# A change to a kernel

A Trainium2 kernel in Tile. Each change is traced through the code before it is run; then its result is given, and at the end why.

## The inputs

From the reference program:

~~~python
kernel_name = 'mk_conv_attn_hybrid_d2_conv_nhwc384_2615e8'
~~~

The reference program's inputs, by name, type and shape:

~~~text
x: float32 [4, 32, 32, 384]
L0_conv_w_q: float32 [384, 384]
L0_conv_b_q: float32 [384]
L0_conv_w_off0: float32 [3, 3, 64, 384]
L0_conv_b_off0: float32 [384]
L0_conv_ln_g: float32 [384]
L0_conv_ln_b: float32 [384]
L0_conv_w_offp: float32 [64, 2]
L0_conv_w_k: float32 [384, 384]
L0_conv_b_k: float32 [384]
L0_conv_w_v: float32 [384, 384]
L0_conv_b_v: float32 [384]
L0_conv_w_out: float32 [384, 384]
L0_conv_b_out: float32 [384]
L0_conv_rpe: float32 [63, 63, 6]
L1_attn_qkv_w: float32 [384, 1152]
L1_attn_qkv_b: float32 [1152]
L1_attn_proj_w: float32 [384, 384]
L1_attn_proj_b: float32 [384]
L1_attn_lambda_k1: float32 [12, 32]
L1_attn_lambda_v1: float32 [12, 32]
L1_attn_lambda_k2: float32 [12, 32]
L1_attn_lambda_v2: float32 [12, 32]
L1_ffn_gate_w: float32 [384, 4]
L1_ffn_gate_b: float32 [4]
L1_ffn_w1: float32 [4, 384, 1536]
L1_ffn_b1: float32 [4, 1536]
L1_ffn_w2: float32 [4, 1536, 384]
L1_ffn_b2: float32 [4, 384]
~~~

## The kernel

This version passes the check below. Parts that the changes do not touch are left out, as marked.

~~~python
import math
from contextlib import ExitStack
import numpy as np
import concourse.bass as bass
import concourse.tile as tile
from concourse import mybir
from concourse.masks import make_identity
from concourse._compat import with_exitstack
F32 = mybir.dt.float32
I32 = mybir.dt.int32
AF = mybir.ActivationFunctionType
ALU = mybir.AluOpType
AX = mybir.AxisListType
PSUM = bass.MemoryType.PSUM
DRAM = bass.MemoryType.DRAM
P = 128
B, HI, WI, NC = 4, 32, 32, 384
N = HI * WI
NB = N // P
CK = NC // P
G, GC = 6, 64
WP = WI + 2
NPIX = (HI + 1) * WP
# ... lines 24 to 76 left out
class Plan:
    LAG = 0.15
    def __init__(self, **bufs):
        self.bufs = bufs
        self.steps = []
    def step(self, name, engine, cost, rank, run, needs=(), takes=(), gives=(), lag=0.0, after=0.0, put=0.0):
        own = name[:-1] if isinstance(name, tuple) else name
        rank += SHIFT.get(group(name, engine), 0.0)
        takes, gives = ([t if isinstance(t, tuple) else (t, own) for t in g] for g in (takes, gives))
        self.steps.append((name, engine, cost, rank, run, list(needs), takes, gives, lag, after, put))
# ... lines 87 to 94 left out
    def emit(self, begin):
# ... lines 96 to 100 left out
        while any(left.values()):
# ... lines 102 to 111 left out
            name, e, cost, _, run, _, takes, gives, lag, _, put = best
# ... lines 113 to 115 left out
            for b, key in takes:
                held[b].append(key)
            for got in gives:
# ... lines 119 to 124 left out
def bc(ap, axis, n):
    dims = [list(d) for d in ap.ap]
    dims.insert(axis, [0, n])
    return bass.AP(ap.tensor, ap.offset, dims)
@with_exitstack
def body(
    ctx: ExitStack,
# ... lines 132 to 137 left out
):
    nc = tc.nc
    ctx.enter_context(nc.allow_non_contiguous_dma(reason="images and small vectors"))
    dram = ctx.enter_context(tc.tile_pool(name="dram", bufs=1, space=DRAM))
    const = ctx.enter_context(tc.tile_pool(name="const", bufs=1))
# ... lines 143 to 145 left out
    ident = const.tile([P, P], F32, tag="ident", name="ident")
    make_identity(nc, ident)
    ones = const.tile([P, P], F32, tag="ones", name="ones")
    nc.vector.memset(ones, 1.0)
    BK, BV, BQ, BO = CK, 2 * CK, 3 * CK, 4 * CK
    B1 = BO + G
    NROW = B1 + E_N * HC
    cols = const.tile([P, NROW], F32, tag="cols", name="cols")
# ... lines 154 to 159 stand in the diff
        for e in range(2):
            r0 = (2 * f + e) * 32
            nc.gpsimd.memset(pick[r0 : r0 + 1, f : f + 1], 1.0)
    token = ab.tile([P, 2], F32, tag="token", name="token")
    nc.gpsimd.memset(token, 0.0)
    widx = [ab.tile([P, NB, G], I32, tag=f"widx{b}", name=f"widx{b}") for b in range(B)]
    q_d = [dram.tile([CK, P, N], F32, tag=f"q_d{b}", name=f"q_d{b}") for b in range(B)]
    k_d = [dram.tile([CK, P, N], F32, tag=f"k_d{b}", name=f"k_d{b}") for b in range(B)]
    v_d = [dram.tile([N, NC], F32, tag=f"v_d{b}", name=f"v_d{b}") for b in range(B)]
    img = [dram.tile([G * NPIX, 2 * GC], F32, tag=f"img{b}", name=f"img{b}") for b in range(B)]
# ... lines 170 to 176 left out
    def row_bcast(dst, src):
        nc.scalar.dma_start(dst, bc(src, 0, P))
# ... lines 179 to 190 left out
    early_ctx = ExitStack()
    early = early_ctx.enter_context(tc.tile_pool(name="early", bufs=1))
# ... lines 193 to 197 left out
    shifts = [
        [ab.tile([P, CK], F32, tag=f"{n}{b}", name=f"{n}{b}") for n in ("gs", "gt")] for b in range(B)
    ]
    xss = {}
    def turn(pt, b, f, c):
        for j in range(4):
            nc.tensor.transpose(
                pt[:, j * P : (j + 1) * P], xss[b, f][:, j, c * P : (c + 1) * P], ident
# ... lines 206 to 221 left out
    def keys_copy(kt, ps, c):
        nc.scalar.activation(kt, ps, AF.Identity, scale=GC**-0.5, bias=cols[:, BK + c : BK + c + 1])
# ... lines 224 to 239 left out
    with tc.tile_pool(name="a_w", bufs=1) as aw, tc.tile_pool(name="a_1", bufs=1) as a1, tc.tile_pool(
        name="a_2", bufs=2
    ) as a2, tc.tile_pool(name="a_3", bufs=2) as a3, tc.tile_pool(name="a_s", bufs=2) as asm, tc.tile_pool(
        name="a_cv", bufs=1, space=PSUM
    ) as pcv, tc.tile_pool(name="a_mm", bufs=2, space=PSUM) as pmm, tc.tile_pool(
        name="a_tr", bufs=3, space=PSUM
    ) as ptr, tc.tile_pool(name="a_st", bufs=1, space=PSUM) as pst:
        by_hand = ExitStack()
        by_hand.enter_context(
# ... lines 249 to 255 left out
        K4 = NB // 2
        plan = Plan(tr=3, mm=2, cv=2, st=1, xin=3, xT=2, oT=2, o=2, pr=1, ga=4, xs00=1, xs01=1, xs10=1, xs11=1, xsT0=1, xsT1=1, kt=5, mv=3, off=3, w=3, pidx=5, w4=5, vt0=1, vt1=1, vt2=1, sh=1)
# ... lines 258 to 267 left out
        blank = a1.tile([P, K4, NC], F32, tag="pr", name="blank")
# ... lines 269 to 289 left out
        for hf in range(2):
            nc.scalar.dma_start(
                rows[BO : BO + G, hf * GC : (hf + 1) * GC], b_off0.rearrange("(g p) -> g p", p=GC)
            )
        wq = aw.tile([P, CK, NC], F32, tag="wq", name="wq")
        wc = aw.tile([P, 9, CK, GC], F32, tag="wc", name="wc")
        lng = aw.tile([P, NC], F32, tag="lng", name="lng")
        lnb = aw.tile([P, NC], F32, tag="lnb", name="lnb")
        wp = aw.tile([P, GC, 2], F32, tag="wp", name="wp")
# ... lines 299 to 309 left out
        for g in range(G):
            r0 = (g % 2) * GC
            step(
                ("wc", g), "SP", 1.5, 3,
                load(wc[r0 : r0 + GC, :, g // 2, :], w_taps[:, :, g * GC : (g + 1) * GC]),
# ... lines 315 to 317 left out
        def small_loads():
            for dst, src in (
                (lng, bc(ln_g, 0, P)), (lnb, bc(ln_b, 0, P)), (ref, c_ref), (base, c_base),
                (wp.rearrange("p c t -> p (c t)"), bc(w_offp.rearrange("c t -> (c t)"), 0, P)),
            ):
                nc.gpsimd.dma_start(dst, src)
        def small_parts():
            nc.vector.tensor_copy(refs, bc(ref[:, :, :], 2, G))
            for g in range(1, G // 2):
                nc.vector.tensor_copy(base[:, 1, 2 * g : 2 * g + 2], base[:, 1, 0:2])
            nc.vector.tensor_copy(starts, bc(base[:, 1, :], 1, NB))
# ... lines 329 to 331 left out
        step("small", "Pool", 14.0, 0, small_loads)
        step("parts", "DVE", 1.0, 5, small_parts, ["small"])
        def columns():
# ... lines 335 to 338 left out
            nc.vector.tensor_scalar(
                cols[:, BK : BK + CK], cols[:, BK : BK + CK], GC**-0.5, None, ALU.mult
# ... lines 341 to 443 left out
        for b in range(B):
            for f in range(2):
                step(
                    ("x", b, f), "SP", 3.3, (0, 2, 10, 14)[b], (lambda b=b, f=f: load_image(b, f)),
                    takes=[("xin", (b, f))], lag=1.6,
# ... lines 449 to 485 left out
        def group_norm(b):
# ... lines 487 to 533 left out
            edge = asm.tile([G, GC], F32, tag="edge", name=f"edge{b}")
# ... lines 535 to 537 left out
            for e in range(2):
                at = 0 if e == 0 else HI
                nc.sync.dma_start(iv[:, at, :, e, :], bc(edge[:, :], 1, WP))
                for side in (0, WP - 1):
                    nc.sync.dma_start(
                        iv[:, 1 - e : 1 - e + HI, side, e, :], bc(edge[:, :], 1, HI)
# ... lines 544 to 592 left out
        def convolved(b, f, c):
            at = places["cv"] = 1 - places.get("cv", 1)
            ps = [t[:, at, :] for t in pcv_s]
            for t in range(9):
                dy, dx = divmod(t, 3)
                for s in range(2):
                    half = slice(s * GC, (s + 1) * GC)
                    for h in range(2):
                        y0 = 16 * f + 8 * h + dy
                        nc.tensor.matmul(
                            ps[s][h * GC : (h + 1) * GC, :],
# ... lines 604 to 616 left out
            if (b, f) not in os_:
                os_[b, f] = a2.tile([P, K4, NC], F32, tag="o", name=f"o{b}_{f}")
            pt = ptr.tile([P, 2, 2, 2, GC], F32, tag="tr", name=f"pt_o{b}_{f}_{c}")
# ... lines 620 to 626 left out
            for s in range(2):
                nc.scalar.copy(
                    os_[b, f].rearrange("p (h j) c -> p j h c", h=2)[
                        :, :, :, c * P + s * GC : c * P + (s + 1) * GC
# ... lines 631 to 635 left out
        def offsets(b, k0, n):
            f, q0 = divmod(k0, K4)
            o = os_[b, f][:, q0 : q0 + n, :]
            blocks = slice(k0, k0 + n)
            def small(tag, *dims, dt=F32, bufs=3):
                t = asm.tile([P, K4, *dims], dt, tag=tag, bufs=bufs, name=f"{tag}{b}_{k0}")
                return t[:, :n]
            mv = small("omv", 2)
            for k in range(n):
                st = asm.tile([P, 6], F32, tag="bn", name=f"obn{b}_{k0 + k}")
                nc.vector.bn_stats(st, o[:, k, :])
                nc.vector.bn_aggr(mv[:, k, :], st)
            a = small("na")
            nc.vector.tensor_scalar(a, mv[:, :, 1], 0.001, None, ALU.add)
            yield
            r = small("nr")
            nc.scalar.activation(r, a, AF.Sqrt)
            yield
            newton(r, a, small("nt"))
            mr = small("omr")
# ... lines 656 to 662 left out
            nc.vector.tensor_tensor(o, o, bc(lng[:, :], 1, n), ALU.mult)
            yield
            nc.vector.tensor_tensor(o, o, bc(lnb[:, :], 1, n), ALU.add)
# ... lines 666 to 668 left out
            off = small("off", G, 2)
            for t_ in range(2):
                pr = a1.tile([P, K4, NC], F32, tag="pr", name=f"pr{b}_{t_}_{k0}")[:, :n]
                nc.vector.tensor_tensor(
                    pr.rearrange("p k (g c) -> p (k g) c", c=GC),
                    o.rearrange("p k (g c) -> p (k g) c", c=GC),
                    bc(wp[:, :, t_], 1, n * G),
# ... lines 676 to 678 left out
                nc.vector.tensor_reduce(
                    off[:, :, :, t_], pr.rearrange("p k (g c) -> p k g c", c=GC), AX.X, ALU.add
                )
                yield
            nc.scalar.activation(off, off, AF.Tanh)
            yield
            pos = small("pos", G, 2, bufs=9)
            nc.vector.scalar_tensor_tensor(pos, off, HI / 2.0, refs[:, blocks], ALU.mult, ALU.add)
            def floor(dst, src):
                i = small("fl_i", G, 2, dt=I32, bufs=1)
                nc.vector.tensor_copy(i, src)
                nc.vector.tensor_copy(dst, i)
                gt = small("fl_g", G, 2, bufs=1)
                nc.vector.tensor_tensor(gt, dst, src, ALU.is_gt)
                nc.vector.tensor_tensor(dst, dst, gt, ALU.subtract)
            w = small("w", G, 2)
            nc.vector.tensor_scalar(w, pos, 0.5, None, ALU.add)
            fl = small("fl", G, 2)
            floor(fl, w)
            nc.vector.tensor_scalar(fl, fl, 0.0, float(WP - 2), ALU.max, ALU.min)
            ad = small("ad", G, bufs=1)
# ... lines 700 to 706 stand in the diff
            nc.vector.tensor_tensor(w, w, fl, ALU.subtract)
# ... lines 708 to 714 stand in the diff
                        w4[:, :, :, s_, e], (w if s_ else w1_)[:, :, :, 0], (w if e else w1_)[:, :, :, 1],
                        ALU.mult,
                    )
            w4s.update({(b, k0 + k): w4[:, k] for k in range(n)})
            yield
            s = small("s", G, 2, bufs=1)
            nc.vector.tensor_scalar(s, pos, -1.0, 1.0, ALU.mult, ALU.add)
            nc.vector.tensor_scalar(s, s, float(-U_LO), float(F_N - 1 - U_LO), ALU.max, ALU.min)
            fs = small("fs", G, 2, bufs=1)
# ... lines 724 to 730 left out
            ad = small("ad2", G, bufs=1)
# ... lines 732 to 738 left out
        xss.update({
            (b, f): (spare, x0)[b % 2][:, 4 * f : 4 * f + 4, :] for b in range(B) for f in range(2)
        })
        def fetch(b, k):
            ga = a3.tile([P, G, 2, 2 * GC], F32, tag="ga", bufs=4, name=f"ga{b}_{k}")
            for g in range(G):
                nc.gpsimd.indirect_dma_start(
                    out=ga[:, g].rearrange("p s c -> p (s c)"),
                    out_offset=None,
                    in_=img[b][:, :],
                    in_offset=bass.IndirectOffsetOnAxis(
                        ap=pidxs[b, k][:, g : g + 1], axis=0
                    ),
                )
            gas[b, k] = ga
        def sampled(b, k):
            f, k4 = divmod(k, 4)
            ga = gas.pop((b, k))
            v = ga.rearrange("p g s (e c) -> p (g s e) c", c=GC)
            nc.vector.tensor_tensor(
                v, v, bc(w4s[b, k].rearrange("p g s e -> p (g s e)"), 2, GC), ALU.mult
            )
            d = a3.tile([P, G, 2 * GC], F32, tag="d", bufs=1, name=f"d{b}_{k}")
            nc.vector.tensor_tensor(d, ga[:, :, 0, :], ga[:, :, 1, :], ALU.add)
            nc.vector.tensor_tensor(
                xss[b, f][:, k4, :].rearrange("p (g c) -> p g c", c=GC),
                d[:, :, :GC], d[:, :, GC:], ALU.add,
# ... lines 766 to 790 left out
        for b in range(B):
            q_at, c_at, x_at = QUERIES[b], CONV[b], KEYS[b]
            before = QUERIES[b - 1] if b else 0
            for f in range(2):
                for c in every:
                    plan.chain(
                        ("T", b, f, c), channels(b, f, c),
                        [("PE", 0.65, before + 6.0 + f), ("ACT", 0.65, 3), ("DVE", 0.72, 3)],
                        {
                            0: {
                                "takes": ["tr"] + ([("xT", (b, f))] if c == 0 else []),
                                "gives": [("xin", (b, f))] if c == CK - 1 else [], "needs": [("x", b, f)] + ([("T", b, f, 0, 0)] if c else []),
                            },
                            1: {"gives": ["tr"]},
                        },
                    )
            plan.chain(
# ... lines 808 to 814 left out
                {
                    0: {"needs": [("T", b, f, c, 2) for f in range(2) for c in every] + [("grp", 1)]},
                    15: {"lag": 2.5}, 16: {"lag": 3.0},
                    **{i: {"takes": [("st", (b, i))]} for i in (1, 3, 5, 9, 13)},
                    **{i + 1: {"gives": [("st", (b, i))]} for i in (1, 3, 5, 9, 13)},
                },
            )
            for c in every if b == 0 else ():
                plan.chain(
                    ("H", c), next_row(c), [("PE", 0.5, -9), ("ACT", 0.3, 1)],
                    {
                        0: {"takes": ["mm"], "needs": [("S", 0, 12), "wq"]},
                        1: {"gives": ["mm"], "needs": [("cols", 1)]},
                    },
                )
            for f in range(2):
                for c in every:
                    plan.chain(
                        ("Q", b, f, c), queries(b, f, c),
                        [("PE", 2.8, q_at + f if b or f else -10), ("ACT", 1.4, 2), ("SP", 1.2, 5)],
                        {
                            0: {
                                "takes": ["mm"], "gives": [("xT", (b, f))] if c == CK - 1 else [],
                                "needs": [("S", b, 11 + f), "wq"] + ([("H", 2, 0)] if b == 0 and f else []),
                            },
                            1: {
                                "takes": ["kt"], "gives": ["mm"],
# ... lines 842 to 844 left out
                            2: {"gives": ["kt"], "lag": 2.5},
                        },
                    )
            for f in range(2):
                for c in every:
                    plan.chain(
# ... lines 851 to 855 left out
                        {
                            0: {
                                "takes": ["cv"],
# ... lines 859 to 861 left out
                            1: {"takes": ["oT"], "gives": ["cv"]},
                            2: {"takes": ["tr"] + ([("o", (b, f))] if c == 0 else []), "gives": ["oT"],
                                "needs": [("C", b, f, 0, 2)] if c else [],
                            },
                            3: {"gives": ["tr"]},
                        },
                    )
                sizes = (K4 // 2, K4 // 2) if b == f == 0 else (K4,)
                for i, n in enumerate(sizes):
                    k0, r = K4 * f + i * n, n / K4
                    o_done, at = i == len(sizes) - 1, 3 + b + 2 * i - (2 if b == f == 0 else 0)
                    plan.chain(
                        ("N", b, k0), offsets(b, k0, n),
# ... lines 875 to 881 left out
                        {
                            0: {
                                "needs": [("C", b, f, c, 3) for c in every] + ["parts"],
                                "takes": [("mv", (b, k0))],
                            },
                            2: {"gives": [("mv", (b, k0))]},
                            7: {"takes": [("pr", (b, k0, 0)), ("off", (b, k0))]},
                            8: {"gives": [("pr", (b, k0, 0))]},
                            9: {
                                "takes": [("pr", (b, k0, 1))], "gives": [("o", (b, f))] if o_done else [],
# ... lines 892 to 902 stand in the diff
                        ("G", b, k), "Pool", 8.6, 1 + b + 0.01 * k, (lambda b=b, k=k: fetch(b, k)),
                        [("N", b, k0, 12), ("S", b, 16)] + [("rec", b, i) for i in range(2 * G)]
                        + [("G", b - 1, i) for i in range(NB) if b]
                        + [("G", b, i) for i in range(k0) if b == B - 2],
                        takes=[("ga", (b, k))], gives=[("pidx", (b, k0))] if done else [],
                    )
                    step(("L", b, k), "queue", 0.0, 0, lambda: None, [("G", b, k)], lag=2.6)
                    step(
                        ("M", b, k), "DVE", 3.4, 2.2 + b, (lambda b=b, k=k: sampled(b, k)),
                        [("L", b, k), ("N", b, k0, 13)] + ([("M", b, k - 1)] if k % K4 else []),
                        takes=[(f"xs{b % 2}{f}", (b, f))] if k % K4 == 0 else [],
                        gives=[("ga", (b, k))] + ([("w4", (b, k0))] if done else []),
# ... lines 915 to 917 left out
                for c in every:
                    plan.chain(
                        ("X", b, f, c), turned(b, f, c),
                        [("PE", 0.65, x_at + 10 * f - 1), ("ACT", 0.85, 2)],
                        {
                            0: {
                                "takes": ["tr"] + ([(f"xsT{f}", (b, f))] if c == 0 else []),
                                "gives": [(f"xs{b % 2}{f}", (b, f))] if c == CK - 1 else [],
# ... lines 926 to 928 left out
                            1: {"gives": ["tr"]},
# ... lines 930 to 933 left out
                for c in every:
                    plan.chain(
                        ("K", b, f, c), keys(b, f, c),
                        [("PE", 2.8, x_at + 10 * f + (0.5, 1.5, 3.5)[c]), ("ACT", 0.75, 2), ("SP", 1.2, 5)],
                        {
                            0: {"takes": ["mm"], "needs": [("X", b, f, i, 1) for i in every] + ["wk"]},
                            1: {"takes": ["kt"], "gives": ["mm"]}, 2: {"gives": ["kt"], "lag": 2.5},
                        },
                    )
                for k4 in range(4):
                    plan.chain(
                        ("V", b, f, k4), values_(b, f, k4),
                        [("PE", 2.1, x_at + 10 * f + (4.5, 5.5, 7, 8)[k4]), ("ACT", 0.55, 2), ("SP", 0.9, 5)],
                        {
                            0: {
                                "takes": ["mm"], "gives": [(f"xsT{f}", (b, f))] if k4 == 3 else [],
                                "needs": [("X", b, f, i, 1) for i in every] + ["wv"],
                            },
                            1: {"takes": [(f"vt{k4 % 3}", (b, f, k4))], "gives": ["mm"]},
                            2: {"gives": [(f"vt{k4 % 3}", (b, f, k4))], "lag": 2.5},
# ... lines 954 to 956 left out
        by_hand.close()
    def layer_norm(pool, small, x, b, name, tag="ln"):
        mv = small.tile([P, NB, 2], F32, tag="mv", name=f"{name}mv{b}")
        for k in range(NB):
            st = small.tile([P, 6], F32, tag="bn", name=f"{name}bn{b}_{k}")
            nc.vector.bn_stats(st, x[:, k, :])
            nc.vector.bn_aggr(mv[:, k, :], st)
        r = rstd_of(small, mv[:, :, 1], 1e-5, [P, NB], f"{name}r{b}")
# ... lines 965 to 969 left out
            yield k, t
    def load_early():
        nc.sync.dma_start(x0, x1_d[0].rearrange("(k p) c -> p k c", p=P))
        nc.sync.dma_start(qkvw, qkv_w.rearrange("(a p) d -> p a d", p=P))
        nc.sync.dma_start(bkv, bc(qkv_b[NC : 3 * NC], 0, P))
    with tc.tile_pool(name="b_w", bufs=1) as bwp, tc.tile_pool(name="b_qkv", bufs=2) as bq, tc.tile_pool(
        name="b_win", bufs=4
# ... lines 977 to 984 stand in the diff
        bo = bwp.tile([P, NC], F32, tag="bo", name="bo")
        units = [(b, h) for b in range(B) for h in range(G)]
        ao = {}
        heads = {}
        HALF = [slice(e * GC, (e + 1) * GC) for e in range(2)]
        FULL = [slice(f * 512, (f + 1) * 512) for f in range(2)]
        SYNC = mybir.DependencyInfo(mybir.DependencyClass.Sync, mybir.DependencyReason.DATA)
        KP = NB // 2
        NP = KP * len(units)
        def load_qk(u):
            b, h = u
            c, r0 = h // 2, (h % 2) * GC
            q = bq.tile([P, N], F32, tag="q", name=f"q{b}_{h}")
            k = bq.tile([P, NB, GC], F32, tag="k", name=f"k{b}_{h}")
            ks = k_d[b][c][r0 : r0 + GC, :].rearrange("p (a e j) -> p a e j", e=2, j=GC)
            for e in range(2):
                nc.sync.dma_start(q[HALF[e], :], q_d[b][c][r0 : r0 + GC, :])
                nc.sync.dma_start(k[HALF[e]], ks[:, :, 1 - e, :])
            return q, k
        def load_v(i):
            b, h = units[i]
            v = bq.tile([P, NB, GC], F32, tag="v", name=f"v{b}_{h}")
            nc.sync.dma_start(
                v, v_d[b][:, h * GC : (h + 1) * GC].rearrange("(k p) c -> p k c", p=P)
# ... lines 1009 to 1012 left out
        def rows_of(p, e):
            return slice(free_rows(2 * (p % KP) + e), HI)
        wholes = {}
        state = {}
        def fetch_windows(p):
            if p < NP:
                b, h = units[p // KP]
                for e in range(2):
                    nb = 2 * (p % KP) + e
                    win = bwin.tile([P, WROWS * WIN], F32, tag="win", name=f"win{b}_{h}_{nb}")
                    nc.gpsimd.indirect_dma_start(
                        out=win[:, : (WROWS - free_rows(nb)) * WIN],
                        out_offset=None,
                        in_=tables[h // 2][:, :],
# ... lines 1027 to 1032 stand in the diff
        def upper(p, e):
            if p < NP:
                whole = bt.tile([P, HI, WIN], F32, tag="t", name=f"t{p}_{e}")
                z = rows_of(p, e).start
                if z:
                    nc.gpsimd.memset(whole[:, :z, :], 0.0)
                t, wholes[p, e] = whole[:, rows_of(p, e), :], whole
                n = t.shape[1] * WIN
# ... lines 1041 to 1045 left out
        def lower(p, e):
            if p < NP:
                tf = ts[p, e].rearrange("p y x -> p (y x)")
                state["gate"] = nc.vector.scalar_tensor_tensor(
# ... lines 1050 to 1056 left out
        def lower_beside(p, e):
            if p < NP:
# ... lines 1059 to 1062 left out
                tc.add_manual_dep(i_.ins, state["gate"].ins.name, SYNC, reason="beside the readings of PSUM")
        def left(p, e):
            if p < NP:
                o = bo_.tile([P, GC], F32, tag="o", bufs=4, name=f"o{p}_{e}")
                nc.scalar.activation(o, twice, AF.Copy, scale=weight(p, e, 2))
                os_[p, e] = o
        def scores(p, step):
            if p >= NP:
                return
            i, kp = divmod(p, KP)
            if step == 0:
                if kp == 0 and i:
                    qk[i] = load_qk(units[i])
                pss[p] = bps.tile([P, 2, N], F32, tag="s", name=f"ps{p}")
# ... lines 1077 to 1080 left out
            for f in range(2):
                at = slice(FULL[f].start + (free_rows(2 * kp + d) * WI if f == 0 else 0), FULL[f].stop)
                z = free_rows(2 * kp + e) * WI if f == 0 else 0
                for q_at in ([slice(0, z), slice(z, 512)] if z and step else [FULL[f]]):
                    for r in range(2):
                        made.append(nc.tensor.matmul(
                            ps[HALF[1 - r], e, q_at], k[HALF[r], 2 * kp + e, :], q[HALF[r], q_at],
# ... lines 1088 to 1122 left out
        def running(p):
            if p < NP:
                i, kp = divmod(p, KP)
                if kp == 1:
                    ms[i] = bm.tile([P, 2, N], F32, tag="m", bufs=1, name=f"m{i}")
                if kp:
                    nc.vector.tensor_tensor(ms[i], Ss[p - 1] if kp == 1 else ms[i], Ss[p], ALU.max)
                if kp == KP - 1:
                    nc.vector.tensor_tensor(ms[i][:, 0, :], ms[i][:, 0, :], ms[i][:, 1, :], ALU.max)
        def highest(i, part):
            if i >= len(units):
                return
            if part == 0:
                pm = bps.tile([P, NB, P], F32, tag="x", name=f"pm{i}")
# ... lines 1137 to 1144 left out
        def spread(i, part):
            if not 0 <= i < len(units):
                return
            if part == 0:
                col = nms.pop(i)
                pb = bps.tile([P, N], F32, tag="x", name=f"pb{i}")
                for j in range(NB):
                    a = col[:, j : j + 1]
                    nc.tensor.transpose(
                        pb[:, j * P : (j + 1) * P],
                        bass.AP(a.tensor, a.offset, [list(a.ap[0]), [0, P]]),
# ... lines 1156 to 1163 left out
        def minus(p):
            if 0 <= p < NP:
                cols_ = slice(0, own.get(p, N))
                at_ = Ss[p][:, :, cols_]
                state["gate"] = nc.vector.tensor_tensor(at_, at_, bc(pbss[p // KP][:, cols_], 1, 2), ALU.add)
        def minus_rest(p):
            if 0 <= p < NP and p % KP:
                own[p] = c_ = N - (288 if toadd and p % KP == KP - 1 else 448)
                at_ = Ss[p][:, :, c_:]
                i_ = nc.gpsimd.tensor_tensor(at_, at_, bc(pbss[p // KP][:, c_:], 1, 2), ALU.add)
                tc.add_manual_dep(i_.ins, state["gate"].ins.name, SYNC, reason="beside the readings of PSUM")
# ... lines 1175 to 1177 left out
        def values(p, part, blocks=range(2)):
            if not 0 <= p < NP:
                return
            i, kp = divmod(p, KP)
            if kp == 0 and part == 0:
                pos[i] = [bps.tile([P, 512], F32, tag=f"o{g}", name=f"po{i}_{g}") for g in range(2)]
            first, last = kp == 0, kp == KP - 1
            for e in blocks:
                for f in range(2):
                    if part == 0:
                        nc.tensor.matmul(
                            pos[i][0][HALF[f], :],
                            vs[i][:, 2 * kp + e, :],
# ... lines 1191 to 1203 left out
            if part == 1:
                del Ss[p]
        def out_of(p):
            i, kp = divmod(p, KP)
            if 0 <= p < NP and kp == KP - 1:
                avs[i] = av = by.tile([P, 2, 512], F32, tag="av", bufs=1, name=f"av{i}")
# ... lines 1210 to 1215 left out
        def to_queries(i, part):
# ... lines 1217 to 1219 left out
            r0 = (h % 2) * GC
            if part == 0:
                pr = bps.tile([P, 2, 512], F32, tag="x", name=f"pr{i}")
# ... lines 1223 to 1232 left out
                state["pr"] = pr
            else:
                pr = state.pop("pr")
# ... lines 1236 to 1239 left out
                nc.vector.tensor_tensor(
                    heads[b].rearrange("p (f j) c -> p j f c", f=2)[:, :, :, r0 : r0 + GC],
                    pr[:, 0].rearrange("p (j f c) -> p j f c", f=2, c=GC),
                    bc(ri.rearrange("p (j f) -> p j f", f=2), 3, GC),
                    ALU.mult,
                )
        waiting = []
# ... lines 1247 to 1253 stand in the diff
            if part == 0:
                for b, k in waiting:
                    if (b, k) not in fetched:
                        fetched[b, k] = xk = fetch_rows(b, k)
                        toadd.append(xk)
                        return
            else:
                while toadd:
                    xk = toadd.pop()
                    i_ = nc.gpsimd.tensor_tensor(xk, xk, bo, ALU.add)
                    tc.add_manual_dep(i_.ins, state["gate"].ins.name, SYNC, reason="beside the readings of PSUM")
        def to_channels(i, part):
# ... lines 1266 to 1268 left out
            if part == 0:
                pi = bps.tile([P, N], F32, tag="x", name=f"pi{i}")
                for j in range(NB):
                    nc.tensor.transpose(pi[:, j * P : (j + 1) * P], heads[b][:, j, :], ident)
                state["pi"] = pi
            else:
# ... lines 1275 to 1277 left out
                nc.scalar.activation(
                    ao[b][:, h // 2, :], state.pop("pi"), AF.Identity, bias=cols[:, at_ : at_ + 1]
# ... lines 1280 to 1282 left out
        def project(part):
            if part == 0:
# ... lines 1285 to 1287 left out
                xk = fetched.pop((b, k))
                py = bps.tile([P, 512], F32, tag="x", name=f"y{b}_{k}")
                products(py, b, k, range(CK))
                state["y"] = b, k, xk, py
            elif part == 1 and "y" in state:
                b, k, xk, py = state.pop("y")
                nc.vector.tensor_tensor(xk, py[:, :NC], xk, ALU.add)
                nc.sync.dma_start(x1_d[b][k * P : (k + 1) * P, :], xk)
# ... lines 1296 to 1300 left out
        def last_pieces(part):
            if part == 0 and late and not fetched:
                what, b, f, at = late.pop(0)
                pl = bps.tile([P, 2, 512], F32, tag="x", name=f"pl{len(late)}")
# ... lines 1305 to 1312 left out
                state["late"] = what, b, f, at, pl
            elif part == 1 and "late" in state:
                what, b, f, at, pl = state.pop("late")
# ... lines 1316 to 1334 left out
        def add_rows_of(k, py):
            xk = fetched.pop((B - 1, k))
            nc.vector.tensor_tensor(xk, py[:, :NC], xk, ALU.add)
            nc.sync.dma_start(x1_d[B - 1][k * P : (k + 1) * P, :], xk)
        measured = []
        def moments(n):
            if not measured:
                state["mv"] = bm.tile([P, NB, 2], F32, tag="mv", bufs=1, name="c_lnmv0")
            for k in range(len(measured), len(measured) + n):
                st = bm.tile([P, 6], F32, tag="bn", name=f"c_lnbn0_{k}")
                nc.vector.bn_stats(st, x0[:, k, :])
                nc.vector.bn_aggr(state["mv"][:, k, :], st)
                measured.append(k)
        def tokens():
            mv = state["mv"]
# ... lines 1350 to 1359 left out
        def turn_first(turned, n, tag):
            pt = bps.tile([P, n, 512], F32, tag=tag, name=f"c_tr0_{tag}")
# ... lines 1362 to 1377 left out
        ):
# ... lines 1379 to 1384 left out
            nc.sync.dma_start(bo, bc(b_out, 0, P))
# ... lines 1386 to 1396 left out
            for g in range(NP):
                i, kp = divmod(g, KP)
                if kp == 0:
# ... lines 1400 to 1410 left out
                if kp == KP - 1:
                    below(g + 2, 1)
                if kp:
                    running(g)
                    if kp == 2:
# ... lines 1416 to 1421 left out
                if kp == 2:
                    to_channels(i - 2, 0)
                    to_channels(i - 2, 1)
                if g == NP - 1:
                    begun = bps.tile([P, 4, 512], F32, tag="s", name="y_begun")
                    for k in range(2):
                        products(begun[:, k, :], B - 1, k, range(CK - 1))
                if kp == KP - 1:
# ... lines 1430 to 1435 left out
                if kp == 0:
                    out_of(g - 5)
                elif kp == 1:
                    to_queries(i - 2, 0)
                if kp % 2 == 0:
                    last_pieces(0)
                    project(0)
                for e in range(2):
                    if kp == KP - 1 and e == 1:
# ... lines 1445 to 1450 stand in the diff
                if g < NP:
                    if kp >= 2:
                        next_rows(1)
# ... lines 1454 to 1462 stand in the diff
                    for k in range(3 * (g - NP + 3), 3 * (g - NP + 4)):
                        fetched[B - 1, k] = xk = fetch_rows(B - 1, k)
                        toadd.append(xk)
            moments(3)
            last = len(units) - 1
            begun = [begun[:, k, :] for k in range(4)]
            spread(last, 0)
            spread(last, 1)
            for part in range(2):
                values(NP - 5, part)
# ... lines 1473 to 1479 left out
            for k in (6, 7):
                fetched[B - 1, k] = xk = fetch_rows(B - 1, k)
                toadd.append(xk)
            products(begun[3], B - 1, 3, range(CK - 1))
            for part in range(2):
                values(NP - 4, part)
            minus(NP - 2)
            weights_of(NP - 2)
            for part in range(2):
                values(NP - 3, part)
# ... lines 1490 to 1492 left out
            for p in range(NP - 2, NP):
                for part in range(2):
                    values(p, part)
# ... lines 1496 to 1510 left out
            py = bps.tile([P, 2, 512], F32, tag="x", name="y_x_4")
# ... lines 1512 to 1517 left out
            py = bps.tile([P, 4, 512], F32, tag="s", name="y_s_6")
# ... lines 1519 to 1524 left out
    ab_ctx.close()
    xpool = early_ctx.enter_context(tc.tile_pool(name="x", bufs=1))
# ... lines 1527 to 1530 left out
    cw = early_ctx.enter_context(tc.tile_pool(name="c_w", bufs=1))
# ... lines 1532 to 1534 left out
    nc.sync.dma_start(bproj, bc(proj_b, 0, P))
    gm = cw.tile([P, CK, P], F32, tag="gm", name="gm")
    nc.sync.dma_start(gm, bc(c_gauss, 1, CK))
    lam = []
    for n, (lk, lv) in enumerate(((lam_k1, lam_v1), (lam_k2, lam_v2))):
        lt = []
        for src in (lk, lv):
            t = cw.tile([P, CK, D1], F32, tag=f"lam{len(lt)}", name=f"lam{n}_{len(lt)}")
            for c in range(CK):
                nc.sync.dma_start(t[:, c, :], bc(src[4 * c : 4 * c + 4, :], 1, D1))
# ... lines 1545 to 1555 left out
    nc.vector.tensor_tensor(gm, gm, bc(lf[:, :], 2, P), ALU.mult)
    for b in range(1, B):
        nc.sync.dma_start(xb[b], x1_d[b].rearrange("(k p) c -> p k c", p=P))
    dw0 = ctx.enter_context(tc.tile_pool(name="d_w0", bufs=1, side="right"))
    wsum = ctx.enter_context(tc.tile_pool(name="d_wa", bufs=1, side="right"))
    ds0 = ctx.enter_context(tc.tile_pool(name="d_s0", bufs=1, side="right"))
    rt = ctx.enter_context(tc.tile_pool(name="rt", bufs=1, side="right"))
# ... lines 1563 to 1576 left out
    tok = rt.tile([P, NB], I32, tag="tok", name="tok")
# ... lines 1578 to 1589 left out
    num_i = rt.tile([1, 16], I32, tag="num_i", name="num_i")
    nc.gpsimd.iota(num_i, pattern=[[1, 16]], base=0, channel_multiplier=0)
    nc.vector.tensor_copy(num, num_i)
    btab = rt.tile([1, N_BLK, 2], I32, tag="btab", name="btab")
# ... lines 1594 to 1608 left out
    def tokens_of(j, small):
# ... lines 1610 to 1612 left out
        en = small.tile([P, 4, 4], F32, tag="en", bufs=4, name=f"en{i}")
        nc.sync.dma_start(
            en[:, : size // P, :], tab_d[bass.DynSlice(r, size), :].rearrange("(p k) c -> p k c", p=P)
        )
        return dict(j=j, i=i, size=size, b=b, en=en)
    def gather(d, small, behind=None):
        i, b = d["i"], d["b"]
        d["ei"] = ei = ds0.tile([P, 4, 2], I32, tag="ei", bufs=4, name=f"ei{i}")
# ... lines 1621 to 1624 left out
        d["xr"] = xr = small.tile([P, 4, NC], F32, tag="xr", name=f"xr{i}")
        return [
            nc.gpsimd.indirect_dma_start(
                out=xr[:, k, :],
                out_offset=None,
                in_=tn_d[: (b + 1) * N, :],
                in_offset=bass.IndirectOffsetOnAxis(ap=ei[:, k, 0:1], axis=0),
# ... lines 1632 to 1634 left out
    def first_weights(d, pool, small):
# ... lines 1636 to 1638 left out
        nc.sync.dma_start(
            t1, w1[bass.DynSlice(e, 1)].rearrange("o (a p) d -> p (o a) d", p=P)
        )
        d["b1"] = c1_ = small.tile([P, HC], F32, tag="b1c", name=f"b1c{i}")
        nc.sync.dma_start(c1_, b1_d[bass.DynSlice(e, 1)].rearrange("o p a -> (o p) a"))
# ... lines 1644 to 1656 left out
        for _ in first_sums_steps(d, half):
# ... lines 1658 to 1673 left out
    with tc.tile_pool(name="c_1", bufs=1) as c1, tc.tile_pool(name="c_2", bufs=2) as c2, tc.tile_pool(
        name="c_s", bufs=2
    ) as cs:
# ... lines 1677 to 1686 left out
        def gate(b):
# ... lines 1688 to 1786 left out
            def entries():
                made = []
                for k in range(NB):
                    for s_ in range(2):
                        i_ = nc.gpsimd.indirect_dma_start(
                            out=tab_d[:, :],
                            out_offset=bass.IndirectOffsetOnAxis(ap=slots[s_][:, k : k + 1], axis=0),
                            in_=ent[b][:, k, s_, :],
                            in_offset=None,
# ... lines 1796 to 1854 left out
        state = {}
# ... lines 1856 to 1983 left out
    with tc.tile_pool(name="d_w1", bufs=1) as dw1, tc.tile_pool(name="d_s1", bufs=1) as ds1, tc.tile_pool(
        name="d_2", bufs=2
    ) as d2p, tc.tile_pool(name="d_h", bufs=1) as dh:
# ... lines 1987 to 2031 left out
        def rows_so_far(d):
            i = d["i"]
            d["rows"] = rows = d2p.tile([P, 4, NC], F32, tag="rows", bufs=1, name=f"rows{i}")
            return [
                nc.gpsimd.indirect_dma_start(
                    out=rows[:, s_, :],
                    out_offset=None,
                    in_=out_r[: (d["b"] + 1) * N, :],
                    in_offset=bass.IndirectOffsetOnAxis(ap=d["ei"][:, s_, 0:1], axis=0),
# ... lines 2041 to 2054 left out
        def store_rows(d, tiles):
            for s_ in tiles:
                i_ = nc.gpsimd.indirect_dma_start(
                    out=out_r,
                    out_offset=bass.IndirectOffsetOnAxis(ap=d["ei"][:, s_, 1:2], axis=0),
                    in_=d["rows"][:, s_, :],
                    in_offset=None,
# ... lines 2062 to 2254 left out
        read, sums, written = rows_so_far(first), second_sums(first, 0) + second_sums(first, 1), last_entries()
# ... lines 2256 to 2333 left out
~~~

## The check

Each version is built for the chip and then run in the instruction-level simulator with its race detector on. The run must end, and the outputs must be finite and agree with the reference within bounds. A version can fail by a data race, a semaphore race, a deadlock, NaN or inf, wrong values, a read of memory that it has not written, or a refusal by the build. The simulator fills memory that was never written with NaN and refuses most reads of bytes that still belong to an earlier tile. Tile gives a tile its slot at its first write; tiles of one tag take their slots in the order in which the code first writes them, while other ready work may be reordered; a deadlock over slots is found when the kernel is built.

## Change 1, to the kernel above

~~~diff
--- before.py
+++ after.py
@@ -154,6 +154,8 @@
     ab_ctx = ExitStack()
     ab = ab_ctx.enter_context(tc.tile_pool(name="ab", bufs=1, side="right"))
     bw = [ab.tile([P, NB, G, 4], F32, tag=f"bw{b}", name=f"bw{b}") for b in range(B)]
+    last_at = ab.tile([P, NB // 2, G], I32, tag="last_at", name="last_at")
+    last_w = ab.tile([P, NB // 2, G, 2, 2], F32, tag="last_w", name="last_w")
     pick = ab.tile([P, 2], F32, tag="pick", name="pick")
     nc.gpsimd.memset(pick, 0.0)
     for f in range(2):
@@ -700,7 +702,8 @@
             nc.vector.scalar_tensor_tensor(
                 ad, fl[:, :, :, 1], float(WP), fl[:, :, :, 0], ALU.mult, ALU.add
             )
-            pidx = small("pidx", G, dt=I32, bufs=5)
+            kept = (b, k0) == (B - 1, K4)
+            pidx = last_at if kept else small("pidx", G, dt=I32, bufs=5)
             nc.vector.tensor_tensor(pidx, ad, bc(base[:, 0, :], 1, n), ALU.add)
             pidxs.update({(b, k0 + k): pidx[:, k] for k in range(n)})
             yield
@@ -708,7 +711,7 @@
             nc.vector.tensor_scalar(w, w, 0.0, 1.0, ALU.max, ALU.min)
             w1_ = small("w1", G, 2, bufs=1)
             nc.vector.tensor_scalar(w1_, w, -1.0, 1.0, ALU.mult, ALU.add)
-            w4 = small("w4", G, 2, 2, bufs=5)
+            w4 = last_w if kept else small("w4", G, 2, 2, bufs=5)
             for s_ in range(2):
                 for e in range(2):
                     nc.vector.tensor_tensor(
@@ -892,11 +895,17 @@
                                 "needs": [("N", b, k0 - n, 9)] if i else [],
                             },
                             10: {"gives": [("pr", (b, k0, 1))]},
-                            12: {"gives": [("off", (b, k0))], "takes": [("w", (b, k0)), ("pidx", (b, k0))]},
-                            13: {"gives": [("w", (b, k0))], "takes": [("w4", (b, k0))]},
+                            12: {
+                                "gives": [("off", (b, k0))],
+                                "takes": [("w", (b, k0))] + ([] if (b, k0) == (B - 1, K4) else [("pidx", (b, k0))]),
+                            },
+                            13: {
+                                "gives": [("w", (b, k0))],
+                                "takes": [] if (b, k0) == (B - 1, K4) else [("w4", (b, k0))],
+                            },
                         },
                     )
-                for k in range(4 * f, 4 * f + 4):
+                for k in range(4 * f, 4 * f + 4) if (b, f) != (B - 1, 1) else ():
                     k0 = k // sizes[0] * sizes[0]
                     done = (k + 1) % sizes[0] == 0
                     step(
@@ -977,8 +986,10 @@
     ) as bwin, tc.tile_pool(name="b_t", bufs=4) as bt, tc.tile_pool(name="b_o", bufs=2) as bo_, tc.tile_pool(
         name="b_s", bufs=6
     ) as bS, tc.tile_pool(name="b_m", bufs=2) as bm, tc.tile_pool(name="b_ao", bufs=1) as bao, tc.tile_pool(
-        name="b_y", bufs=3
-    ) as by, tc.tile_pool(name="b_ps", bufs=1, space=PSUM) as bps:
+        name="b_y", bufs=1
+    ) as by, tc.tile_pool(name="b_ps", bufs=1, space=PSUM) as bps, ExitStack() as by_turns:
+        top = {"g": tc.tile_pool(name="b_g", bufs=1)}
+        top["g"] = by_turns.enter_context(top["g"])
         wo = bwp.tile([P, CK, NC], F32, tag="wo", name="wo")
         twice = bwp.tile([P, GC], F32, tag="twice", name="twice")
         nc.vector.tensor_tensor(twice, ident[:, :GC], ident[:, GC:], ALU.add)
@@ -1027,6 +1038,32 @@
                         in_offset=bass.IndirectOffsetOnAxis(ap=widx[b][:, nb, h : h + 1], axis=0),
                     )
                     wins[p, e] = win
+        LAST = KP
+        def sample(j, part):
+            if part < 3:
+                if part == 0:
+                    state["ga"] = top["g"].tile([P, G, 2, 2 * GC], F32, tag="ga", name=f"ga{B - 1}_{KP + j}")
+                ga = state["ga"]
+                for h in range(2 * part, 2 * part + 2):
+                    nc.gpsimd.indirect_dma_start(
+                        out=ga[:, h].rearrange("p s c -> p (s c)"),
+                        out_offset=None,
+                        in_=img[B - 1][:, :],
+                        in_offset=bass.IndirectOffsetOnAxis(ap=last_at[:, j, h : h + 1], axis=0),
+                    )
+                return
+            ga = state["ga"]
+            if part == 3:
+                v = ga.rearrange("p g s (e c) -> p (g s e) c", c=GC)
+                nc.vector.tensor_tensor(
+                    v, v, bc(last_w[:, j].rearrange("p g s e -> p (g s e)"), 2, GC), ALU.mult
+                )
+            else:
+                nc.vector.tensor_tensor(ga[:, :, 0, :], ga[:, :, 0, :], ga[:, :, 1, :], ALU.add)
+                nc.vector.tensor_tensor(
+                    xss[B - 1, 1][:, j, :].rearrange("p (g c) -> p g c", c=GC),
+                    ga[:, :, 0, :GC], ga[:, :, 0, GC:], ALU.add,
+                )
         def weight(p, e, i):
             b, h = units[p // KP]
             return bw[b][:, 2 * (p % KP) + e, h, i : i + 1]
@@ -1247,7 +1284,7 @@
         fetched = {}
         toadd = []
         def fetch_rows(b, k):
-            xk = by.tile([P, NC], F32, tag="xk", bufs=8, name=f"xk{b}_{k}")
+            xk = top["x"].tile([P, NC], F32, tag="xk", name=f"xk{b}_{k}")
             nc.sync.dma_start(xk, xs_in[b, k * P : (k + 1) * P, :])
             return xk
         def next_rows(part):
@@ -1445,6 +1482,8 @@
                         lower_beside(g + 2, e)
                     else:
                         lower(g + 2, e)
+                if kp < 2 and 0 < i <= LAST:
+                    sample(i - 1, 3 + kp)
                 if kp == KP - 1:
                     highest(i, 1)
                 minus_rest(g - 3)
@@ -1454,9 +1493,14 @@
                     if kp in (1, 2):
                         next_rows(0)
                 fetch_windows(g + 4)
+                if i < LAST and kp:
+                    sample(i, kp - 1)
                 if g == NP - 2:
                     moments(3)
                 right(g + 1)
+                if g == LAST * KP + 1:
+                    by_turns.close()
+                    top["x"] = by_turns.enter_context(tc.tile_pool(name="b_x", bufs=8))
                 if g == 15 * KP:
                     load_early()
                 if g in (NP - 3, NP - 2):
~~~

### Trace

1. The diff, hunk by hunk.
 - Pool `ab` (right side) gets `last_at` [P,4,G] I32 and `last_w` [P,4,G,2,2] F32. That is 96 + 384 bytes per partition.
 - `offsets`: for `(b, k0) == (3, 4)`, `pidx` and `w4` become these two tiles.
 - Plan: steps 12 and 13 of that chain take no `pidx` or `w4` token.
 - Plan: steps G, L and M vanish for (3,1), that is k = 4..7.
 - Phase B pools: `b_y` default bufs go 3 to 1. `b_g` opens in `by_turns`.
 - New `sample(j, part)` gathers into `ga` and writes `xss[3,1][:, j]`.
 - `fetch_rows` allocates `xk` from `top["x"]`, a pool of 8.
 - Main loop: calls to `sample`, then at g = 17 `b_g` closes and `b_x` opens.

2. Do the new `ab` tiles match the views they replace? NB = 8 and K4 = 4. For b = 3, `sizes` is `(K4,)`, so k0 is 0 or 4 and n = 4. `small` returns `t[:, :n]` of [P,4,...], the same shape as `last_at` and `last_w`. `pidx[:, k]` and `w4[:, :, :, s_, e]` index them equally. Each is written in exactly one call, so no second generation of the bytes exists. Closed.

3. Do tokens stay balanced? For (3,4) the `pidx` token was given by G with `done`, and `w4` by M with `done`. Both givers are gone, and so are both takes. Token `ga` was taken and given per k, and `xs11` was taken per half. The M step that took `xs11` for (3,1) is removed, so nothing waits for a giver inside M. G for other images needs `("G", b - 1, i)` with b - 1 at most 2, or `("G", b, i)` with b = 2. Neither names (3, 4..7).

4. Does X of (3,1) still ask the plan for M? Its `needs` and the lines between M and X are left out. The printed side evidence is that `turn` and `xss` are defined outside phase A, and `last_pieces` in phase B carries `what, b, f, at`. That fits turns of the last half being made in phase B already. The deciding lines are left out, so this stays a risk and not a finding.

5. The `sample` trips by hand, with KP = 4 and LAST = 4.
 - g = 0: i = 0, kp = 0, neither call runs.
 - g = 1: `sample(0, 0)` allocates `ga` and gathers h = 0, 1.
 - g = 2: part 1, h = 2, 3. g = 3: part 2, h = 4, 5. All six groups are filled.
 - g = 4: `sample(0, 3)` multiplies. g = 5: `sample(0, 4)` adds, and later in the same trip `sample(1, 0)` allocates the next `ga`.
 - Middle, g = 9: `sample(1, 4)`, then `sample(2, 0)`.
 - Last, g = 13..15 gather j = 3, g = 16 multiplies, g = 17 adds.
 At g = 17 `i < LAST` is false, so no `ga` is opened again. `state["ga"]` always names the tile whose gathers came before.

6. Could `ga` with one slot deadlock? The first write of tile j+1 is its gather in part 0. The last reader of tile j is the final add of part 4, earlier in program order on DVE. That add waits for the six gathers, the multiply, the add before it and the `x0` block. No cycle appears.

7. Are the gathers' sources ready? `last_at` is written in phase A by `tensor_tensor(pidx, ad, ...)`, and `img[3]` by the record and edge stores. The old G needed ("S",3,16) and `rec`, and these producers remain. Tile records the DRAM and SBUF accesses and waits on the producer's completion, which is what the Trainium skill's DMA page demands for a DMA that reads an earlier DMA's bytes. The gathers are indirect and issued from GpSimd, as that page requires.

8. Are the DVE operands legal? `v, v, bc(last_w...)`: `ga` viewed [P, 24, 64], and `last_w[:, j]` flattened to 24 entries with a zero step of 64. Both lie in SBUF, fp32, from partition 0, so the different-quadrant hang does not arise. The add writes exactly over its first input, not shifted, so in-place order is harmless. The last add reads `ga[:, :, 0, :64]` and `[64:]` into [P, 6, 64] of `x0`, matching 384 columns. The sum (s0 + s1), then e0 + e1, is the same as `sampled`.

9. Pool turnover. At g = 17 `sample(3, 4)` precedes `by_turns.close()`, so every access to `ga` is traced before release. `by_turns` is entered last in the printed `with`, so `b_g` is on top there. A further `with` surrounds the main loop and its header is left out. Whether it holds an SBUF pool above `b_g` cannot be read.

10. Is `top["x"]` needed before g = 17? `fetch_rows` runs from `next_rows(0)` over `waiting`. An image's rows can wait only after all six heads are through `to_channels(i - 2, ...)`, which for b = 0 means i = 7, kp = 2, g = 30. The tail calls come near g = 93 and later. The key exists by then.

11. Space. The old `xk` held 8 × 1536 = 12288 bytes in `b_y`, now in `b_x`. `b_g` holds 6·2·128·4 = 6144 bytes at the same place earlier. The peak grows only by 480 bytes in `ab`, less whatever `b_y` saves with bufs = 1. A printed tile there, `av`, already had `bufs=1`. Hidden `b_y` tiles with default bufs would at least serialise more.

12. Does anything read `xss[3,1]` before g = 17? `last_pieces(0)` runs at every even kp from g = 0 with only `late and not fetched` as guard. The order and filling of `late` is left out. With two pieces per unit, nine slots (g = 0..16) come before the blocks are complete. If pieces of (3,1) stand among those nine, stale `x0` would be turned and the values would be wrong. If pieces of other halves come first, or `late` is filled later, it holds. Carrying `b` and `f` in each piece suits several halves, but the printed lines do not settle it.

13. Does anything overwrite `x0` too soon? `load_early()` runs at g = 60, after the last sample at g = 17, and late readers precede it in the passing order. The earlier contents, b = 1, were read by phase A turns. Tile orders both pairs. Closed.

14. Weighing. Tokens, shapes, slot lifetimes, operand rules and space all close. The riskiest new access is the write of `xss[B - 1, 1][:, j, :]` at g = 5, 9, 13 and 17 against readers in `last_pieces`. No printed line shows a reader before g = 17, and none excludes one. The first failure, if any, would be wrong values there. Next is the close of `b_g` inside the unseen `with`. On the printed lines the forecast is a pass with real doubt.

Verdict before the run: it passes the check (chance of passing: 60 in 100).

### Result

The version passed the check.

## Why change 1 passed

A near version read memory that it had not written, or went out of bounds:

~~~text
RuntimeError: Attempt to read data for sbuf tensor ga3_5_4319 (id: 555) accessed memory that's potentially conflicting with
  - ga3_4_4089 (line 1045, id: 521)
~~~

From that version to this one:

~~~diff
--- before.py
+++ after.py
@@ -1494,6 +1494,6 @@
                         next_rows(0)
                 fetch_windows(g + 4)
-                if i < LAST and kp < 3:
-                    sample(i, kp)
+                if i < LAST and kp:
+                    sample(i, kp - 1)
                 if g == NP - 2:
                     moments(3)
~~~

The weak place is `state["ga"]`: a single name, with `b_g` at `bufs=1`, serves both the gathers of one block and the arithmetic of the block before. In `sample`, part 0 rebinds it, parts 0 to 2 fill groups 0 to 5, part 3 multiplies and part 4 adds.

Here `if i < LAST and kp:` with `sample(i, kp - 1)` gathers at kp 1 to 3. At g = 4, `sample(0, 3)` runs with no rebinding after it. At g = 5, `sample(0, 4)` stands earlier in the body than `sample(1, 0)`, so the add still finds block 0's tile.

The near version had `kp < 3` and `sample(i, kp)`. At g = 4 it ran `sample(0, 3)`, then `sample(1, 0)`, which made `ga3_5` and gathered only groups 0 and 1. At g = 5 `sample(0, 4)` added over all six groups of `ga3_5`; groups 2 to 5 still held `ga3_4`'s bytes. The message names that pair, a read of `ga3_5` conflicting with `ga3_4`; that the add is the reader follows from the code.

The rule is the checker's: it refuses most reads of bytes of an earlier tile before the new tile writes them, and this add's among them. Tile orders accesses to the tile named and cannot correct a Python name bound too early.

On a chip. No chip run of this version is shown, and a pass in the simulator leaves that open.

The trace in hindsight. Step 5 decided it: "`sample(0, 4)` adds, and later in the same trip `sample(1, 0)` allocates the next `ga`", and `state["ga"]` names the filled tile. Step 14 nevertheless ranked another access riskiest, so the place the near run exposes was closed but not singled out.

The trips recount correctly: last add g = 17, first row fetch through `waiting` g = 30, nine even slots from 0 to 16, 480 new bytes in `ab`.

Steps 4, 9 and 12 rested on left-out lines, as did step 10's view of when `waiting` is filled, on which g = 30 depends, step 13's place for late readers and step 11's remaining `b_y` tiles. The pass settles for this run that the plan drains, that `by_turns` can close there, that the space fits, and that no piece reads the last block with harmful effect before it is ready.

To carry over. When gathers are spread over loop trips and share one state entry and one slot with a later multiply and add, write out the trip where the next allocation meets the previous block's last use, and check which comes first in the body.
